# Expert-weight ring moved into the key-feature buffer, attention and expert loops merged per engine, and the last tiles written by a plain scatter

A Trainium2 kernel in raw Bass, reviewed for correctness before it was run.

## The reference

~~~python
import numpy as np
import jax
import jax.numpy as jnp
def _softmax(x, axis=-1):
    return jax.nn.softmax(x, axis=axis)
def _gelu(x):
    return jax.nn.gelu(x, approximate=True)
def _silu(x):
    return jax.nn.silu(x)
def _sigmoid(x):
    return jax.nn.sigmoid(x)
def _layernorm(x, axis=-1, eps=1e-05):
    m = jnp.mean(x, axis=axis, keepdims=True)
    v = jnp.var(x, axis=axis, keepdims=True)
    return (x - m) / jnp.sqrt(v + eps)
def _scatter_add(tgt, idx, src, axis=0):
    return tgt.at[idx].add(src)
def _segment_sum(src, seg, n):
    return jax.ops.segment_sum(src, seg, n)
kernel_name = 'mk_prb_d1_jaxref_r8_f8fe02'
def setup_inputs(seed: int=0):
    np.random.seed(seed)
    _w = jnp.asarray
    def _L0_attn_setup():
        import jax, jax.numpy as jnp
        import numpy as np
        B, N, D = (2, 1024, 128)
        H = 16
        HD = D // H
        EPS = 1e-06
        def _feature_map(a):
            return jax.nn.elu(a) + 1.0
        key = jax.random.key(seed)
        ks = jax.random.split(key, 5)
        scale = 1.0 / np.sqrt(D)
        return {'x': jax.random.normal(ks[0], (B, N, D), dtype=jnp.float32), 'Wq': jax.random.normal(ks[1], (D, D), dtype=jnp.float32) * scale, 'Wk': jax.random.normal(ks[2], (D, D), dtype=jnp.float32) * scale, 'Wv': jax.random.normal(ks[3], (D, D), dtype=jnp.float32) * scale, 'Wo': jax.random.normal(ks[4], (D, D), dtype=jnp.float32) * scale}
    _L0_attn_in = _L0_attn_setup()
    def _L0_ffn_setup():
        import jax, jax.numpy as jnp
        import numpy as np
        E, D, F = (8, 128, 512)
        B, S = (4, 256)
        def _layernorm(x, g, b, eps=1e-05):
            mu = jnp.mean(x, axis=-1, keepdims=True)
            var = jnp.var(x, axis=-1, keepdims=True)
            return (x - mu) * jax.lax.rsqrt(var + eps) * g + b
        key = jax.random.key(seed)
        ks = jax.random.split(key, 5)
        return {'input_features': jax.random.normal(ks[0], (B, S, D), jnp.float32), 'centroids': jax.random.normal(ks[1], (E, D), jnp.float32) * 0.1, 'ln_g': jnp.ones((E, D), jnp.float32), 'ln_b': jnp.zeros((E, D), jnp.float32), 'w1': jax.random.normal(ks[2], (E, F, D), jnp.float32) * (1.0 / np.sqrt(D).astype(np.float32)), 'b1': jnp.zeros((E, F), jnp.float32), 'w2': jax.random.normal(ks[3], (E, D, F), jnp.float32) * (1.0 / np.sqrt(F).astype(np.float32)), 'b2': jnp.zeros((E, D), jnp.float32)}
    _L0_ffn_in = _L0_ffn_setup()
    _d = {'L0_attn_x': _L0_attn_in['x'], 'L0_attn_Wq': _L0_attn_in['Wq'], 'L0_attn_Wk': _L0_attn_in['Wk'], 'L0_attn_Wv': _L0_attn_in['Wv'], 'L0_attn_Wo': _L0_attn_in['Wo'], 'L0_ffn_centroids': _L0_ffn_in['centroids'], 'L0_ffn_ln_g': _L0_ffn_in['ln_g'], 'L0_ffn_ln_b': _L0_ffn_in['ln_b'], 'L0_ffn_w1': _L0_ffn_in['w1'], 'L0_ffn_b1': _L0_ffn_in['b1'], 'L0_ffn_w2': _L0_ffn_in['w2'], 'L0_ffn_b2': _L0_ffn_in['b2']}
    _x0 = _d['L0_attn_x']
    _d['L0_attn_x'] = jax.random.normal(jax.random.fold_in(jax.random.key(seed), 1), (16, 256, 128), dtype=_x0.dtype)
    del _x0
    return _d
def reference(L0_attn_x, L0_attn_Wq, L0_attn_Wk, L0_attn_Wv, L0_attn_Wo, L0_ffn_centroids, L0_ffn_ln_g, L0_ffn_ln_b, L0_ffn_w1, L0_ffn_b1, L0_ffn_w2, L0_ffn_b2):
    def _L0_attn_ref(x, Wq, Wk, Wv, Wo):
        import jax, jax.numpy as jnp
        import numpy as np
        B, N, D = (2, 1024, 128)
        H = 16
        HD = D // H
        EPS = 1e-06
        def _feature_map(a):
            return jax.nn.elu(a) + 1.0
        b, n, d = x.shape
        q = _feature_map((x @ Wq.T).reshape(b, n, H, HD))
        k = _feature_map((x @ Wk.T).reshape(b, n, H, HD))
        v = (x @ Wv.T).reshape(b, n, H, HD)
        kv = jnp.einsum('bnhd,bnhm->bhdm', k, v)
        k_sum = k.sum(axis=1)
        numerator = jnp.einsum('bnhd,bhdm->bnhm', q, kv)
        denominator = jnp.einsum('bnhd,bhd->bnh', q, k_sum)[..., None]
        out = numerator / (denominator + EPS)
        out = out.reshape(b, n, d)
        return out @ Wo.T
    def _L0_ffn_ref(input_features, centroids, ln_g, ln_b, w1, b1, w2, b2):
        import jax, jax.numpy as jnp
        import numpy as np
        E, D, F = (8, 128, 512)
        B, S = (4, 256)
        def _layernorm(x, g, b, eps=1e-05):
            mu = jnp.mean(x, axis=-1, keepdims=True)
            var = jnp.var(x, axis=-1, keepdims=True)
            return (x - mu) * jax.lax.rsqrt(var + eps) * g + b
        Bf, Sf, Df = input_features.shape
        x = input_features.reshape(-1, Df)
        aff = x @ centroids.T
        assign = jnp.argmax(aff, axis=1)
        order = jnp.argsort(assign)
        xs = x[order]
        es = assign[order]
        alpha = jax.nn.sigmoid(jnp.take_along_axis(aff[order], es[:, None], axis=1))
        nE = centroids.shape[0]
        y = jnp.zeros_like(xs)
        for e in range(nE):
            h = _layernorm(xs, ln_g[e], ln_b[e])
            h = jax.nn.relu(h @ w1[e].T + b1[e])
            ye = xs + h @ w2[e].T + b2[e]
            y = y + jnp.where((es == e)[:, None], ye, 0.0)
        out_sorted = alpha * y + (1.0 - alpha) * xs
        inv = jnp.argsort(order)
        return out_sorted[inv].reshape(Bf, Sf, Df)
    x = L0_attn_x
    xn = _layernorm(x, axis=-1)
    x = x + _L0_attn_ref(xn, L0_attn_Wq, L0_attn_Wk, L0_attn_Wv, L0_attn_Wo) + _L0_ffn_ref(xn, L0_ffn_centroids, L0_ffn_ln_g, L0_ffn_ln_b, L0_ffn_w1, L0_ffn_b1, L0_ffn_w2, L0_ffn_b2)
    return x
_drawn_inputs = setup_inputs
def setup_inputs(seed=0):
    import zlib
    import numpy as np
    out = dict(_drawn_inputs(seed))
    spreads = {'L0_ffn_ln_g': (1.0, 0.2),
     'L0_ffn_ln_b': (0.0, 0.276),
     'L0_ffn_b1': (0.0, 0.284),
     'L0_ffn_b2': (0.0, 0.1)}
    factors = {'L0_attn_Wq': 7.135, 'L0_attn_Wk': 3.773}
    for name, (base, spread) in spreads.items():
        noise = np.random.default_rng([zlib.crc32(name.encode()), seed]).standard_normal(out[name].shape)
        drawn = base * np.exp(spread * noise) if base else spread * noise
        out[name] = jnp.asarray(drawn.astype(out[name].dtype))
    for name, factor in factors.items():
        out[name] = (out[name] * factor).astype(out[name].dtype)
    return out
~~~

## The kernel before

This version passed the check below.

Parts that the change does not touch are left out, as marked.

~~~python
import concourse.bass as bass
from concourse import mybir
from contextlib import ExitStack
def linear_attention_and_routed_experts(
    nc, x_dram, wq_dram, wk_dram, wv_dram, wo_dram, cent_dram, g_dram, b_dram, w1_dram, b1_dram, w2_dram, b2_dram, out_dram,
):
    f32, bf16, f16, i32 = mybir.dt.float32, mybir.dt.bfloat16, mybir.dt.float16, mybir.dt.int32
    ALU = mybir.AluOpType
    ACT = mybir.ActivationFunctionType
    AX = mybir.AxisListType
    P = 128
    NB, NS, D = x_dram.shape
    NTOK = NB * NS
    NT = NTOK // P
    TB = NS // P
    _, FC, E = b1_dram.shape
    F = FC * P
    H = 16
    HD = D // H
    KVW = D + H
    NSTEP = NT + E - 1
    ZW = D + 4
    AT_C, AT_ALPHA = D, D + 1
    EPS_LN, EPS_ATT = 1e-5, 1e-6
    CHUNK = (0, 8, 20, 32)
    NCH = len(CHUNK) - 1
    TC = 12
    X_FIRST = 4
    TG = 4
    XN_ACT = (3, 2, 1)
    CHOOSE = (0, 16, 28, 32)
    STORES = 4
    NG = NT // TG
    LAG = 1
    V_BANKS = 3
    K_BANKS = 4
    TOKENS_AT = 10
    KV_PER_BANK = 3
    AHEAD = 4
    W1_RING = 4
    PARTS = 4
    TH = NT // PARTS
    PER_WORD = 3
    TURN = 3
    FFN_AT = NB + 1
    G_LATE, G_EVERY = 6, 3
    PIECES = 8
    TP = NT // PIECES
    TO_TILES = 1.5 * P * 2.0 ** 23
    WORDS = NSTEP // PER_WORD
    assert D == P and TB == 2 and NSTEP == WORDS * PER_WORD and 8 * NT <= 256 and E == 8
    x_t = x_dram.rearrange("b (p j) d -> p b j d", p=P)
    out_t = out_dram.rearrange("b (p j) d -> p b j d", p=P)
    z_dram = nc.dram_tensor("z_rows", (NTOK, ZW), f32, kind="Internal").ap()
    z_t = z_dram.rearrange("(b p j) d -> p b j d", p=P, j=TB)
    out_rows = out_dram.rearrange("b n d -> (b n) d")
    ctx = ExitStack()
    with ctx:
        def sb(name, shape, dt=f32):
            return ctx.enter_context(nc.sbuf_tensor(name, shape, dt))
        def sem(name):
            return ctx.enter_context(nc.semaphore(name))
        bank = [ctx.enter_context(nc.psum_tensor(f"bank{i}", [P, 512], f32)) for i in range(8)]
        RANKS, TOKENS, KV = 7, 7, (5, 6, 4, 5, 6, 4)
        ZT, HT = 0, 5
        wq, wk, wo = (sb(n, [P, D]) for n in ("wq", "wk", "wo"))
        cent_wv = sb("cent_wv", [P, E + D])
        ln_g, ln_b = sb("ln_g", [P, E]), sb("ln_b", [P, E])
        w1_now = sb("w1_now", [P, W1_RING, F])
        w2 = sb("w2", [P, E * FC * D])
        b1 = sb("b1", [P, FC, E])
        b2 = sb("b2", [P, E * D])
        ident = sb("ident", [P, P])
        head_mask = sb("head_mask", [P, KVW])
        before = sb("before", [P, P], bf16)
        ones = sb("ones", [P, P], bf16)
        lane_neg = sb("lane_neg", [P, P, NT], f16)
        lane_row = sb("lane_row", [P, P], bf16)
# ... lines 79 to 115 left out
        tile_val = sb("tile_val", [P, NT, NT], f16)
        token_at = sb("token_at", [P, NT], i32)
        starts = sb("starts", [P, E - 1])
        past = sb("past", [P, NSTEP, E - 1])
        ex_f, row_pos, row_ex, own = (sb(n, [P, NSTEP]) for n in ("ex_f", "row_pos", "row_ex", "own"))
        code = sb("code", [1, NSTEP])
        code_p = sb("code_p", [1, NSTEP])
        word_f, word = sb("word_f", [1, WORDS]), sb("word", [1, WORDS], i32)
        v_all = sb("v_all", [P, NT, E + KVW])
        feat_k = sb("feat_k", [P, NT, D])
        kv_all = sb("kv_all", [P, NB, KVW])
        k_neg, k_exp = sb("k_neg", [P, 2, TB * P]), sb("k_exp", [P, K_BANKS, TB * P])
        q_neg, q_exp = k_neg, k_exp
        feat_q = sb("feat_q", [P, 2, TB * P])
        den, rden = sb("den", [P, TB, H]), sb("rden", [P, TB, H])
        heads = sb("heads", [P, 2, TB, D])
        headsT = sb("headsT", [P, 2, TB * P])
        scaled = sb("scaled", [P, TURN, D])
        rowsT = xn
        zT = sb("zT", [P, 2, P])
        hT = sb("hT", [P, 2, F])
        weight = sb("weight", [P, 2, 1])
        y_own = sb("y_own", [P, 2, D])
        x_first_in = sem("x_first_in")
        x_in = [sem(f"x_in{c}") for c in range(NCH)]
        cent_wv_in, small_in, bias_in, attw_in, w2_in = (sem(n) for n in ("cent_wv_in", "small_in", "bias_in", "attw_in", "w2_in"))
        w1_in = [sem(f"w1_in{i}") for i in range(W1_RING)]
        z_out = sem("z_out")
        gather_in = [sem(f"gather_in{i}") for i in range(AHEAD)]
        base_out = sem("base_out")
        y_out = sem("y_out")
        const_step, const_ready, ident_ready = sem("const_step"), sem("const_ready"), sem("ident_ready")
        aug_ready, rows_ready, lane_full, starts_full = (
            sem(n) for n in ("aug_ready", "rows_ready", "lane_full", "starts_full"))
        stat_done, chain, var_ready, std_ready = sem("stat_done"), sem("chain"), sem("var_ready"), sem("std_ready")
        xn_by_dve, xn_by_act, rstd_ready = sem("xn_by_dve"), sem("xn_by_act"), sem("rstd_ready")
        xt_done, xnT_ready = sem("xt_done"), sem("xnT_ready")
        route, max_ready, sig_exp, chosen_ready, meta_ready = (
            sem(n) for n in ("route", "max_ready", "sig_exp", "chosen_ready", "meta_ready"))
        ranks_done, tok_done, index_ready, expert_ready = (sem(n) for n in ("ranks_done", "tok_done", "index_ready", "expert_ready"))
        lane_ready, tile_val_ready, own_ready = sem("lane_ready"), sem("tile_val_ready"), sem("own_ready")
        v_done, v_copied = sem("v_done"), sem("v_copied")
        k_done, k_neg_ready, k_exp_ready, k_summed, kv_done, kv_ready = (
            sem(n) for n in ("k_done", "k_neg_ready", "k_exp_ready", "k_summed", "kv_done", "kv_ready"))
# ... lines 160 to 168 left out
        def wait_for(eng, s, n):
            if n > 0:
                eng.wait_ge(s, n)
        def hidden_bank(s):
            return 3 - s % 2
        def y_bank(s):
            return 7 - s % 2
        def q_bank(b):
            return bank[1 if b % 2 else 3]
        def num_bank(b):
            return bank[4 if b % 2 else 7]
        def out_bank(b):
            return bank[1 if b == NB - 1 else 2 if b % 2 else 6]
        def one(v, i):
            return v[:, bass.ds(i, 1), 0:D].rearrange("p a d -> p (a d)")
        class Steps:
            def __init__(self, eng):
                self.eng, self.loaded = eng, {}
            def word(self, s):
                w = s // PER_WORD
                if w not in self.loaded:
                    self.loaded[w] = self.eng.value_load(word[0:1, w:w + 1], min_val=0, max_val=256 ** PER_WORD - 1)
                return self.loaded[w], 8 * (s % PER_WORD)
            def expert(self, s):
                v, at = self.word(s)
                return (v >> at) & 7 if at else v & 7
# ... lines 195 to 198 left out
        def _(sp):
# ... lines 200 to 203 left out
            for c in range(NCH):
                load_x(X_FIRST if c == 0 else CHUNK[c], CHUNK[c + 1]).then_inc(x_in[c], 16)
            sp.dma_start(cent_wv[:, 0:E], cent_dram).then_inc(cent_wv_in, 16)
            sp.dma_start(cent_wv[:, E:E + D], wv_dram).then_inc(cent_wv_in, 16)
            for dst, src in ((wk, wk_dram), (wq, wq_dram), (wo, wo_dram)):
                sp.dma_start(dst[:, :], src).then_inc(attw_in, 16)
            for dst, src in ((ln_g, g_dram), (ln_b, b_dram)):
                sp.dma_start(dst[:, :], src).then_inc(small_in, 16)
            sp.dma_start(b1[:, :, :], b1_dram).then_inc(bias_in, 16)
            sp.dma_start(b2[:, :], b2_dram.rearrange("e d -> (e d)").partition_broadcast(P)).then_inc(bias_in, 16)
            sp.dma_start(w2[:, :], w2_dram).then_inc(w2_in, 16)
            sp.wait_ge(aug_ready, 2)
            sp.wait_ge(meta_ready, 2)
            sp.wait_ge(xn_by_act, NG)
            sp.wait_ge(xn_by_dve, NG)
            for c in range(STORES):
                pairs = slice(c * NB // STORES, (c + 1) * NB // STORES)
                part = slice(c * NT // STORES, (c + 1) * NT // STORES)
                sp.dma_start(z_t[:, pairs, :, :], xn[:, part, :].rearrange("p (b j) d -> p b j d", j=TB)).then_inc(z_out, 16)
            def fetch_w1(s):
                e = steps.expert(s)
                wait_for(sp, h_done, s - W1_RING + 1)
                sp.dma_start(w1_now[:, s % W1_RING, :], w1_dram[:, bass.ds(e * F, F)]).then_inc(w1_in[s % W1_RING], 16)
            def store_base(c):
                part = slice(c * TP, (c + 1) * TP)
                sp.wait_ge(base_ready, (c + 1) * TP // TB)
                sp.dma_start(out_t[:, c * TP // TB:(c + 1) * TP // TB, :, :],
                             x[:, part, :].rearrange("p (b j) d -> p b j d", j=TB)).then_inc(base_out, 16)
            sp.wait_ge(expert_ready, 1)
            steps = Steps(sp)
            for s in range(W1_RING):
                fetch_w1(s)
            for c in range(PIECES - 1):
                store_base(c)
            for s in range(W1_RING, W1_RING + 2):
                fetch_w1(s)
            store_base(PIECES - 1)
            for s in range(W1_RING + 2, NSTEP):
                fetch_w1(s)
            sp.wait_ge(base_out, 16 * PIECES)
            sp.wait_ge(y_out, 16 * NT)
        @block.gpsimd
        def _(pool):
            g = nc.gpsimd
            fine = {"allow_small_or_imprecise_dtypes": True}
            g.iota(lane_row[:, :], pattern=[[-1, P]], base=0, channel_multiplier=0, **fine).then_inc(rows_ready, 1)
            g.iota(start_row[:, :], pattern=[[P, NT]], base=0, channel_multiplier=0, **fine).then_inc(rows_ready, 1)
            g.memset(ident[:, :], 0.0).then_inc(const_step, 1)
            g.memset(head_mask[:, :], 1.0).then_inc(const_step, 1)
            g.memset(before[:, :], 1.0).then_inc(const_step, 1)
            pool.wait_ge(const_step, 3)
            g.affine_select(out=ident[:, :], in_=ident[:, :], compare_op=ALU.not_equal, fill=1.0, base=0,
                            pattern=[[-1, P]], channel_multiplier=1).then_inc(ident_ready, 1)
            for col, shape in ((head_mask[:, 0:D], [0, HD]), (head_mask[:, D:KVW], [0, 1])):
                pat = [[-HD, H], shape]
                v = col.rearrange("p (h j) -> p h j", h=H)
                g.affine_select(out=v, in_=v, compare_op=ALU.is_ge, fill=0.0, base=0,
                                pattern=pat, channel_multiplier=1).then_inc(const_step, 1)
            pool.wait_ge(const_step, 5)
            for col, shape in ((head_mask[:, 0:D], [0, HD]), (head_mask[:, D:KVW], [0, 1])):
                v = col.rearrange("p (h j) -> p h j", h=H)
# ... lines 265 to 272 left out
            g.iota(token_no[:, :], pattern=[[NS, NB], [1, TB]], base=-(NTOK // 2), channel_multiplier=TB, **fine).then_inc(const_ready, 1)
            g.iota(reach[:, :, :], pattern=[[P, NSTEP], [-P, E - 1]], base=0, channel_multiplier=0, **fine).then_inc(const_ready, 1)
            g.iota(step_8[:, :], pattern=[[8, NSTEP]], base=0, channel_multiplier=0, **fine).then_inc(const_ready, 1)
            g.iota(step_pos[:, :], pattern=[[P, NSTEP]], base=0, channel_multiplier=1, **fine).then_inc(const_ready, 1)
            for j in range(PER_WORD):
                g.memset(place_in_word[:, j:j + 1], float(256 ** j)).then_inc(const_ready, 1)
            g.memset(v_all[:, :, E + D:E + KVW], 1.0).then_inc(aug_ready, 1)
            g.memset(xn[:, :, AT_ALPHA + 1:ZW], 0.0).then_inc(aug_ready, 1)
            def gather(t):
                wait_for(pool, gather_in[t % AHEAD], 16 * (t // AHEAD))
                g.indirect_dma_start(
                    out=rows[:, t, :], out_offset=None, in_=z_dram,
                    in_offset=bass.IndirectOffsetOnAxis(ap=token_at[:, t:t + 1], axis=0),
                ).then_inc(gather_in[t % AHEAD], 16)
            def scatter(t):
                pool.wait_ge(y_ready, min(t + E, NSTEP))
                g.indirect_dma_start(
                    out=out_rows, out_offset=bass.IndirectOffsetOnAxis(ap=token_at[:, t:t + 1], axis=0),
                    in_=rows[:, t, 0:D], in_offset=None, compute_op=ALU.add,
                ).then_inc(y_out, 16)
            for b in range(NB):
                pool.wait_ge(k_exp_ready, b + 1)
                two = feat_k[:, TB * b:TB * (b + 1), :].rearrange("p j d -> p (j d)")
                g.tensor_tensor(two, two, k_exp[:, b % K_BANKS, :], ALU.add).then_inc(k_summed, 1)
            pool.wait_ge(z_out, 16 * STORES)
            pool.wait_ge(index_ready, 1)
            gather(0)
            gathers = iter(range(1, NT))
            for b in range(NB):
                pool.wait_ge(q_done, b + 1)
                gather(next(gathers))
            pool.wait_ge(num_done, NB)
            gather(next(gathers))
            for s in range(NT - G_LATE - NB - 2):
                pool.wait_ge(h_done, s + 1)
                gather(next(gathers))
            pool.wait_ge(base_out, 16 * PIECES)
            for t in range(NT):
                scatter(t)
                if t % G_EVERY == 1 and t // G_EVERY < G_LATE:
                    gather(next(gathers))
        @block.scalar
        def _(act):
            a = nc.scalar
            def sqrt_of(c):
                part = slice(CHUNK[c], CHUNK[c + 1])
                act.wait_ge(var_ready, c + 1)
                a.activation(std[:, :, part], var_e[:, :, part], ACT.Sqrt).then_inc(std_ready, 1)
            def copy_xnT(gr):
                act.wait_ge(xt_done, gr + 1)
                a.activation(xnT[:, gr * TG * P:(gr + 1) * TG * P], bank[gr % 2][:, :], ACT.Copy).then_inc(xnT_ready, 1)
            def normalise(gr):
                act.wait_ge(rstd_ready, chunk_of(gr * TG) + 1)
                for t in range(gr * TG, gr * TG + XN_ACT[chunk_of(gr * TG)]):
                    last = a.activation(xn[:, t, 0:D], x[:, t, :], ACT.Identity, bias=shift[:, t:t + 1], scale=rstd[:, 0, t:t + 1])
                last.then_inc(xn_by_act, 1)
            def expand_lanes():
                act.wait_ge(rows_ready, 1)
                a.activation(lane_neg[:, :, :], lane_row[:, :].unsqueeze(2).to_broadcast([P, P, NT]), ACT.Copy).then_inc(lane_full, 1)
            def copy_v(b):
                act.wait_ge(v_done, b + 1)
                a.activation(v_all[:, TB * b:TB * (b + 1), 0:E + D],
                             bank[2 + b % V_BANKS][:, 0:TB * (E + D)].rearrange("p (j d) -> p j d", j=TB), ACT.Copy).then_inc(v_copied, 1)
            act.wait_ge(rows_ready, 1)
            a.activation(warm[:, :], lane_row[:, 0:1], ACT.Sqrt)
            expand_lanes()
# ... lines 339 to 348 left out
            for gr in range(2, NG + LAG):
# ... lines 350 to 356 left out
                for j in range(TG // TB):
                    copy_v((gr - LAG) * TG // TB + j)
            act.wait_ge(max_ready, len(CHOOSE) - 1)
            a.activation(alpha_e[:, :], aff_max[:, :], ACT.Exp, scale=-1.0).then_inc(sig_exp, 1)
            def exp_of_k(b):
                part, neg = b % K_BANKS, b % 2
                act.wait_ge(k_done, b + 1)
                wait_for(act, k_summed, b - K_BANKS + 1)
                a.activation(k_neg[:, neg, :], bank[part][:, 0:TB * P], ACT.Relu, scale=-1.0).then_inc(k_neg_ready, 1)
                a.activation(feat_k[:, TB * b:TB * (b + 1), :].rearrange("p j d -> p (j d)"), bank[part][:, 0:TB * P], ACT.Relu)
                act.wait_ge(k_neg_ready, b + 1)
                a.activation(k_exp[:, part, :], k_neg[:, neg, :], ACT.Exp, scale=-1.0).then_inc(k_exp_ready, 1)
            for b in range(NB):
                exp_of_k(b)
            def exp_of_q(b, par):
                act.wait_ge(q_done, b + 1)
                wait_for(act, q_ready, b - 1)
                a.activation(q_neg[:, par, :], q_bank(b)[:, 0:TB * P], ACT.Relu, scale=-1.0).then_inc(q_neg_ready, 1)
                act.wait_ge(q_neg_ready, b + 1)
                a.activation(q_exp[:, par, :], q_neg[:, par, :], ACT.Exp, scale=-1.0).then_inc(q_exp_ready, 1)
            def copy_headsT(b, par):
                act.wait_ge(ht_done, b + 1)
                a.activation(headsT[:, par, :], bank[HT][:, 0:TB * P], ACT.Copy).then_inc(ht_copied, 1)
            def hidden(s, par, e):
                act.wait_ge(h_done, s + 1)
                for c in range(FC):
                    last = a.activation(hT[:, par, c * P:(c + 1) * P], bank[hidden_bank(s)][:, c * P:(c + 1) * P], ACT.Relu,
                                        bias=b1[:, c, bass.ds(e, 1)])
                last.then_inc(h_ready, 1)
            def copy_rowsT(t):
                act.wait_ge(turn_done, t + 1)
                a.activation(rowsT[:, t, 0:D], bank[ZT][:, 0:P], ACT.Copy).then_inc(rowsT_ready, 1)
            act.wait_ge(k_summed, NB - 2)
            for j in range(FFN_AT):
                s = j - FFN_AT
                if j < NB:
                    exp_of_q(j, j % 2)
                if s >= -2:
                    copy_rowsT(s + 2)
                if 0 <= j - 2:
                    copy_headsT(j - 2, j % 2)
            act.wait_ge(bias_in, 16 * 2)
            act.wait_ge(expert_ready, 1)
            steps = Steps(act)
            for s in range(NSTEP):
                if s + 2 < NT:
                    copy_rowsT(s + 2)
                hidden(s, s % 2, steps.expert(s))
                if s + FFN_AT - 2 < NB:
                    copy_headsT(s + FFN_AT - 2, (s + FFN_AT) % 2)
        @block.tensor
        def _(pe):
            t_ = nc.tensor
            pe.wait_ge(ident_ready, 1)
            def transpose_x(gr):
                pe.wait_ge(xn_by_dve, gr + 1)
                pe.wait_ge(xn_by_act, gr + 1)
                wait_for(pe, xnT_ready, gr - 1)
                for j in range(TG):
                    last = t_.transpose(bank[gr % 2][:, j * P:(j + 1) * P], xn[:, gr * TG + j, 0:D], ident[:, :])
                last.then_inc(xt_done, 1)
            def values(b):
                pe.wait_ge(xnT_ready, TB * b // TG + 1)
                wait_for(pe, v_copied, b - V_BANKS + 1)
                for j in range(TB):
                    t = TB * b + j
                    last = t_.matmul(bank[2 + b % V_BANKS][:, j * (E + D):(j + 1) * (E + D)], xnT[:, t * P:(t + 1) * P], cent_wv[:, :],
                                     start=True, stop=True)
                last.then_inc(v_done, 1)
            for gr in range(NG):
                transpose_x(gr)
# ... lines 428 to 434 left out
            def ranks():
# ... lines 436 to 438 left out
                t_.matmul(bank[RANKS][:, 0:E * NT], before[:, :], hot, start=True, stop=True)
                t_.matmul(bank[RANKS][:, E * NT:2 * E * NT], ones[:, :], hot, start=True, stop=True).then_inc(ranks_done, 1)
            def tokens():
                pe.wait_ge(tile_val_ready, 1)
                for t in range(NT):
                    if t % TH == 0:
                        pe.wait_ge(lane_ready, t // TH + 1)
                    last = t_.matmul(bank[TOKENS][:, 0:NT], lane_hot[:, :, t], tile_val[:, :, t],
                                     start=(t == 0), stop=(t == NT - 1))
                last.then_inc(tok_done, 1)
            def project_k(b):
                pe.wait_ge(xnT_ready, NG)
# ... lines 451 to 453 left out
                for j in range(TB):
                    t = TB * b + j
                    last = t_.matmul(bank[b % K_BANKS][:, j * P:(j + 1) * P], xnT[:, t * P:(t + 1) * P], wk[:, :], start=True, stop=True)
                last.then_inc(k_done, 1)
            def keys_values(b):
                pe.wait_ge(k_summed, b + 1)
                wait_for(pe, kv_ready, (b // KV_PER_BANK - len(KV) // 2 + 1) * KV_PER_BANK)
                at = b % KV_PER_BANK * KVW
                for j in range(TB):
                    last = t_.matmul(bank[KV[b // KV_PER_BANK]][:, at:at + KVW], feat_k[:, TB * b + j, :], v_all[:, TB * b + j, E:E + KVW],
                                     start=(j == 0), stop=(j == TB - 1))
                last.then_inc(kv_done, 1)
            def project_q(b):
                wait_for(pe, q_ready, b - 1)
                t_.matmul(q_bank(b)[:, 0:TB * P], wq[:, :], xnT[:, b * (TB * P):(b + 1) * (TB * P)], start=True, stop=True)\
                  .then_inc(q_done, 1)
            def num(b, par):
                pe.wait_ge(q_ready, b + 1)
                pe.wait_ge(kv_ready, NB)
# ... lines 473 to 475 left out
                for j in range(TB):
                    mm = t_.matmul(num_bank(b)[:, j * KVW:(j + 1) * KVW], feat_q[:, par, j * P:(j + 1) * P], kv_all[:, b, :],
                                   start=True, stop=True)
                mm.then_inc(num_done, 1)
            def turn_heads(b, par):
                pe.wait_ge(heads_ready, b + 1)
                wait_for(pe, ht_copied, b)
                for j in range(TB):
                    mm = t_.transpose(bank[HT][:, j * P:(j + 1) * P], heads[:, par, j, :], ident[:, :])
                mm.then_inc(ht_done, 1)
            def out_project(b, par):
                pe.wait_ge(ht_copied, b + 1)
                wait_for(pe, base_ready, b - 1)
                for j in range(TB):
                    mm = t_.matmul(out_bank(b)[:, j * D:(j + 1) * D], headsT[:, par, j * P:(j + 1) * P], wo[:, :],
                                   start=True, stop=True)
                mm.then_inc(att_done, 1)
            def turn_rows(t):
                pe.wait_ge(scaled_ready, t + 1)
                wait_for(pe, rowsT_ready, t)
                t_.transpose(bank[ZT][:, 0:P], scaled[:, t % TURN, :], ident[:, :]).then_inc(turn_done, 1)
            def hidden(s, par):
                pe.wait_ge(zt_ready, s + 1)
                pe.wait_ge(w1_in[s % W1_RING], 16 * (s // W1_RING + 1))
                if s == 1:
                    pe.wait_ge(base_ready, NB - 2)
                for c in range(FC):
                    last = t_.matmul(bank[hidden_bank(s)][:, c * P:(c + 1) * P], w1_now[:, s % W1_RING, c * P:(c + 1) * P], zT[:, par, :],
                                     start=True, stop=True)
                last.then_inc(h_done, 1)
            def second(s, par, e):
                pe.wait_ge(h_ready, s + 1)
                wait_for(pe, y_own_ready, s - 1)
                if s == 0:
                    pe.wait_ge(heads_ready, NB - 1)
                if s == 1:
                    pe.wait_ge(base_ready, NB - 1)
                for c in range(FC):
                    last = t_.matmul(bank[y_bank(s)][:, 0:D], hT[:, par, c * P:(c + 1) * P],
                                     w2[:, bass.ds(e * (FC * D) + c * D, D)], start=(c == 0), stop=(c == FC - 1))
                last.then_inc(y_done, 1)
            pe.wait_ge(attw_in, 16 * 3)
            pe.wait_ge(aug_ready, 1)
            for b in range(K_BANKS):
                project_k(b)
            ranks()
            for b in range(NB - 1):
                if b + K_BANKS < NB:
                    project_k(b + K_BANKS)
                keys_values(b)
                if b == TOKENS_AT:
                    tokens()
            pe.wait_ge(k_exp_ready, NB)
            project_q(0)
            keys_values(NB - 1)
            for j in range(1, FFN_AT):
                s = j - FFN_AT
                if j < NB:
                    project_q(j)
                if s >= -2:
                    turn_rows(s + 2)
                num(j - 1, (j - 1) % 2)
                if j >= 2:
                    turn_heads(j - 2, j % 2)
                if j >= 3:
                    out_project(j - 3, (j - 3) % 2)
            pe.wait_ge(w2_in, 16)
            pe.wait_ge(expert_ready, 1)
            steps = Steps(pe)
            for s in range(NSTEP + 1):
                j = s + FFN_AT
                if s + 2 < NT:
                    turn_rows(s + 2)
                if s < NSTEP:
                    hidden(s, s % 2)
                if j - 2 < NB:
                    turn_heads(j - 2, j % 2)
                if s >= 1:
                    second(s - 1, (s - 1) % 2, steps.expert(s - 1))
                if j - 3 < NB:
                    out_project(j - 3, (j - 3) % 2)
        @block.vector
        def _(dve):
            v_ = nc.vector
            def statistics(c):
                if c < NCH:
                    dve.wait_ge(x_in[c] if c else x_first_in, 16)
                    for t in range(CHUNK[c], CHUNK[c + 1]):
                        if t == X_FIRST:
# ... lines 565 to 575 left out
            def moments(c, filling):
# ... lines 577 to 587 left out
                v_.tensor_scalar(var_e[:, 0, part], var, 1.0, EPS_LN, ALU.mult, ALU.add)
                v_.tensor_scalar(var_e[:, 1, part], var, 1.0 + EPS_LN, EPS_LN * EPS_LN, ALU.mult, ALU.add).then_inc(var_ready, 1)
            def rsqrts(c, filling):
                part = slice(CHUNK[c], CHUNK[c + 1])
# ... lines 592 to 637 left out
            def choose(c):
# ... lines 639 to 651 left out
                if c == len(CHOOSE) - 2:
                    last.then_inc(chosen_ready, 1)
            def weights():
                dve.wait_ge(sig_exp, 1)
# ... lines 656 to 677 left out
            def slot_tokens():
                dve.wait_ge(tok_done, 1)
                v_.tensor_scalar(token_at[:, :], bank[TOKENS][:, 0:NT], float(NTOK // 2), None, ALU.add).then_inc(index_ready, 1)
            def staircase():
                dve.wait_ge(const_ready, 14)
                then(v_.tensor_scalar(starts[:, :], upto[:, NT:(E - 1) * NT + 1:NT], float(NTOK - 1), None, ALU.min))
                then(v_.tensor_tensor(past[:, :, :], reach[:, :, :], starts[:, :].unsqueeze(1).to_broadcast([P, NSTEP, E - 1]), ALU.is_gt))
                v_.tensor_reduce(ex_f[:, :], past[:, :, :], AX.X, ALU.add).then_inc(own_ready, 1)
            def words():
                dve.wait_ge(own_ready, 1)
# ... lines 688 to 691 left out
                then(v_.tensor_reduce(word_f[:, :], code_p[:, :].rearrange("p (w j) -> p w j", j=PER_WORD), AX.X, ALU.add))
                v_.tensor_copy(word[:, :], word_f[:, :]).then_inc(expert_ready, 1)
            def owners():
                then(v_.scalar_tensor_tensor(row_pos[:, :], ex_f[:, :], -float(P), step_pos[:, :], ALU.mult, ALU.add))
# ... lines 696 to 708 left out
            def mask_kv(g):
                some = slice(g * KV_PER_BANK, min((g + 1) * KV_PER_BANK, NB))
                n = some.stop - some.start
                dve.wait_ge(kv_done, some.stop)
                v_.tensor_tensor(kv_all[:, some, :], bank[KV[g]][:, 0:n * KVW].rearrange("p (b c) -> p b c", c=KVW),
                                 head_mask[:, :].unsqueeze(1).to_broadcast([P, n, KVW]), ALU.mult).then_inc(kv_ready, n)
# ... lines 715 to 727 left out
            mask_kv(5)
            def scale(t):
                dve.wait_ge(gather_in[t % AHEAD], 16 * (t // AHEAD + 1))
                wait_for(dve, turn_done, t - TURN + 1)
                v_.tensor_scalar(scaled[:, t % TURN, :], rows[:, t, 0:D], rows[:, t, AT_C:AT_C + 1], None, ALU.mult).then_inc(scaled_ready, 1)
            def features_q(b, par):
                dve.wait_ge(q_exp_ready, b + 1)
                wait_for(dve, num_done, b - 1)
                v_.scalar_tensor_tensor(feat_q[:, par, :], q_bank(b)[:, 0:TB * P], 0.0, q_exp[:, par, :], ALU.max, ALU.add)\
                  .then_inc(q_ready, 1)
            def divide(b, par, between):
                dve.wait_ge(num_done, b + 1)
                nd = num_bank(b)[:, 0:TB * KVW].rearrange("p (j c) -> p j c", j=TB)
                v_.tensor_scalar(den[:, :, :], nd[:, :, D:KVW], EPS_ATT, None, ALU.add).then_inc(den_ready, 1)
                between()
                dve.wait_ge(den_ready, b + 1)
# ... lines 744 to 746 left out
                v_.tensor_tensor(heads[:, par, :, :].rearrange("p j (h m) -> p j h m", h=H),
                                 nd[:, :, 0:D].rearrange("p j (h m) -> p j h m", h=H),
                                 rden[:, :, :].unsqueeze(3).to_broadcast([P, TB, H, HD]), ALU.mult).then_inc(heads_ready, 1)
            def add_attention(b):
                dve.wait_ge(att_done, b + 1)
                two = x[:, b * TB:(b + 1) * TB, :]
                v_.tensor_tensor(two, out_bank(b)[:, 0:TB * D].rearrange("p (j d) -> p j d", j=TB), two, ALU.add).then_inc(base_ready, 1)
            def turned(s, par, e, tile):
                dve.wait_ge(rowsT_ready, min(s + 1, NT))
                wait_for(dve, h_done, s - 1)
                v_.tensor_scalar(zT[:, par, :], one(rowsT, tile), ln_g[:, bass.ds(e, 1)], ln_b[:, bass.ds(e, 1)],
                                 ALU.mult, ALU.add).then_inc(zt_ready, 1)
            def result(s, par, e, tile):
                dve.wait_ge(y_done, s + 1)
                v_.tensor_tensor(weight[:, par, :], own[:, s:s + 1], rows[:, bass.ds(tile, 1), AT_ALPHA:AT_ALPHA + 1].rearrange("p a d -> p (a d)"),
                                 ALU.mult).then_inc(weight_ready, 1)
                v_.tensor_tensor(y_own[:, par, :], bank[y_bank(s)][:, 0:D], b2[:, bass.ds(e * D, D)], ALU.add).then_inc(y_own_ready, 1)
            def accumulate(s, par, tile):
                dve.wait_ge(weight_ready, s + 1)
                dve.wait_ge(y_own_ready, s + 1)
                wait_for(dve, y_ready, s)
                v_.scalar_tensor_tensor(one(rows, tile), y_own[:, par, :], weight[:, par, :], one(rows, tile), ALU.mult, ALU.add)\
                  .then_inc(y_ready, 1)
            def nothing_between():
                pass
            def attention(j):
                q = (lambda: features_q(j, j % 2)) if j < NB else nothing_between
                if 0 <= j - 1 < NB:
                    divide(j - 1, (j - 1) % 2, q)
                else:
                    q()
            for j in range(FFN_AT - 1):
                s = j - FFN_AT
                attention(j)
                if s + TURN >= 0:
                    scale(s + TURN)
                if j >= 3:
                    add_attention(j - 3)
            dve.wait_ge(small_in, 16 * 2)
            dve.wait_ge(bias_in, 16 * 2)
            dve.wait_ge(own_ready, 2)
            steps = Steps(dve)
            for s in range(-1, NSTEP + 2):
                j = s + FFN_AT
                if s >= 2:
                    result(s - 2, s % 2, steps.expert(s - 2), steps.tile(s - 2))
                attention(j)
                if s >= 2:
                    accumulate(s - 2, s % 2, steps.tile(s - 2))
                if s + 1 < NSTEP:
                    turned(s + 1, (s + 1) % 2, steps.expert(s + 1), steps.tile(s + 1))
                if s + TURN < NT:
                    scale(s + TURN)
                if j - 3 < NB:
                    add_attention(j - 3)
def kernel(L0_attn_x, L0_attn_Wq, L0_attn_Wk, L0_attn_Wv, L0_attn_Wo, L0_ffn_centroids, L0_ffn_ln_g, L0_ffn_ln_b,
           L0_ffn_w1, L0_ffn_b1, L0_ffn_w2, L0_ffn_b2):
    import numpy as np
    import concourse.bacc as bacc
    from concourse.bass_utils import run_bass_kernel_spmd
    P = 128
    x = np.ascontiguousarray(L0_attn_x)
    w1, b1, w2 = (np.asarray(v) for v in (L0_ffn_w1, L0_ffn_b1, L0_ffn_w2))
    E, F, D = w1.shape
    C = F // P
# ... lines 812 to 823 left out
    for name, a in laid.items():
        a = np.ascontiguousarray(a)
        arrays["in_" + name] = a
        args.append(nc.dram_tensor("in_" + name, a.shape, mybir.dt.from_np(a.dtype), kind="ExternalInput").ap())
    args.append(nc.dram_tensor("out", x.shape, mybir.dt.from_np(x.dtype), kind="ExternalOutput").ap())
# ... lines 829 to 832 left out
~~~

## The change

The change deepens the `w1` prefetch ring to eight slots by reusing `feat_k` once the key/value products are done. It folds each engine's attention loop and expert loop into one loop over `j`, so the two phases overlap by one more trip, and it issues row gathers earlier. For the last three tiles the stored base rows are gathered back and added on the Vector engine, so those tiles leave by a plain scatter instead of a slower accumulating one at the tail.

~~~diff
--- before.py
+++ after.py
@@ -36,15 +36,19 @@
     K_BANKS = 4
     TOKENS_AT = 10
     KV_PER_BANK = 3
     AHEAD = 4
-    W1_RING = 4
+    W1_RING = 8
     PARTS = 4
     TH = NT // PARTS
     PER_WORD = 3
     TURN = 3
-    FFN_AT = NB + 1
-    G_LATE, G_EVERY = 6, 3
+    LOOK = 3
+    FFN_AT = NB
+    G_TWO = (2, 5, 8, 11, 14)
+    S_TWO = (3, 6)
+    LATE = 3
+    LATE_AT = 20
     PIECES = 8
     TP = NT // PIECES
     TO_TILES = 1.5 * P * 2.0 ** 23
     WORDS = NSTEP // PER_WORD
@@ -65,9 +69,8 @@
         ZT, HT = 0, 5
         wq, wk, wo = (sb(n, [P, D]) for n in ("wq", "wk", "wo"))
         cent_wv = sb("cent_wv", [P, E + D])
         ln_g, ln_b = sb("ln_g", [P, E]), sb("ln_b", [P, E])
-        w1_now = sb("w1_now", [P, W1_RING, F])
         w2 = sb("w2", [P, E * FC * D])
         b1 = sb("b1", [P, FC, E])
         b2 = sb("b2", [P, E * D])
         ident = sb("ident", [P, P])
@@ -122,15 +125,17 @@
         code_p = sb("code_p", [1, NSTEP])
         word_f, word = sb("word_f", [1, WORDS]), sb("word", [1, WORDS], i32)
         v_all = sb("v_all", [P, NT, E + KVW])
         feat_k = sb("feat_k", [P, NT, D])
+        w1_now = feat_k
         kv_all = sb("kv_all", [P, NB, KVW])
         k_neg, k_exp = sb("k_neg", [P, 2, TB * P]), sb("k_exp", [P, K_BANKS, TB * P])
         q_neg, q_exp = k_neg, k_exp
         feat_q = sb("feat_q", [P, 2, TB * P])
         den, rden = sb("den", [P, TB, H]), sb("rden", [P, TB, H])
         heads = sb("heads", [P, 2, TB, D])
         headsT = sb("headsT", [P, 2, TB * P])
+        base_late = sb("base_late", [P, LATE, D])
         scaled = sb("scaled", [P, TURN, D])
         rowsT = xn
         zT = sb("zT", [P, 2, P])
         hT = sb("hT", [P, 2, F])
@@ -141,8 +146,10 @@
         cent_wv_in, small_in, bias_in, attw_in, w2_in = (sem(n) for n in ("cent_wv_in", "small_in", "bias_in", "attw_in", "w2_in"))
         w1_in = [sem(f"w1_in{i}") for i in range(W1_RING)]
         z_out = sem("z_out")
         gather_in = [sem(f"gather_in{i}") for i in range(AHEAD)]
+        base_in = [sem(f"base_in{i}") for i in range(LATE)]
+        late_ready = sem("late_ready")
         base_out = sem("base_out")
         y_out = sem("y_out")
         const_step, const_ready, ident_ready = sem("const_step"), sem("const_ready"), sem("ident_ready")
         aug_ready, rows_ready, lane_full, starts_full = (
@@ -177,9 +184,11 @@
             return bank[1 if b % 2 else 3]
         def num_bank(b):
             return bank[4 if b % 2 else 7]
         def out_bank(b):
-            return bank[1 if b == NB - 1 else 2 if b % 2 else 6]
+            return bank[{NB - 2: 1, NB - 1: 4}.get(b, 2 if b % 2 else 6)]
+        def w1_place(s):
+            return w1_now[:, s % W1_RING * FC:(s % W1_RING + 1) * FC, :]
         def one(v, i):
             return v[:, bass.ds(i, 1), 0:D].rearrange("p a d -> p (a d)")
         class Steps:
             def __init__(self, eng):
@@ -222,24 +231,22 @@
                 sp.dma_start(z_t[:, pairs, :, :], xn[:, part, :].rearrange("p (b j) d -> p b j d", j=TB)).then_inc(z_out, 16)
             def fetch_w1(s):
                 e = steps.expert(s)
                 wait_for(sp, h_done, s - W1_RING + 1)
-                sp.dma_start(w1_now[:, s % W1_RING, :], w1_dram[:, bass.ds(e * F, F)]).then_inc(w1_in[s % W1_RING], 16)
+                sp.dma_start(w1_place(s).rearrange("p c d -> p (c d)"), w1_dram[:, bass.ds(e * F, F)]).then_inc(w1_in[s % W1_RING], 16)
             def store_base(c):
                 part = slice(c * TP, (c + 1) * TP)
                 sp.wait_ge(base_ready, (c + 1) * TP // TB)
                 sp.dma_start(out_t[:, c * TP // TB:(c + 1) * TP // TB, :, :],
                              x[:, part, :].rearrange("p (b j) d -> p b j d", j=TB)).then_inc(base_out, 16)
             sp.wait_ge(expert_ready, 1)
+            sp.wait_ge(kv_done, NB)
             steps = Steps(sp)
             for s in range(W1_RING):
                 fetch_w1(s)
-            for c in range(PIECES - 1):
+            for c in range(PIECES):
                 store_base(c)
-            for s in range(W1_RING, W1_RING + 2):
-                fetch_w1(s)
-            store_base(PIECES - 1)
-            for s in range(W1_RING + 2, NSTEP):
+            for s in range(W1_RING, NSTEP):
                 fetch_w1(s)
             sp.wait_ge(base_out, 16 * PIECES)
             sp.wait_ge(y_out, 16 * NT)
         @block.gpsimd
@@ -283,13 +290,24 @@
                 g.indirect_dma_start(
                     out=rows[:, t, :], out_offset=None, in_=z_dram,
                     in_offset=bass.IndirectOffsetOnAxis(ap=token_at[:, t:t + 1], axis=0),
                 ).then_inc(gather_in[t % AHEAD], 16)
-            def scatter(t):
+            def gather_base(i):
+                g.indirect_dma_start(
+                    out=base_late[:, i, :], out_offset=None, in_=out_rows,
+                    in_offset=bass.IndirectOffsetOnAxis(ap=token_at[:, NT - LATE + i:NT - LATE + i + 1], axis=0),
+                ).then_inc(base_in[i], 16)
+            def scatter_added(t):
                 pool.wait_ge(y_ready, min(t + E, NSTEP))
                 g.indirect_dma_start(
                     out=out_rows, out_offset=bass.IndirectOffsetOnAxis(ap=token_at[:, t:t + 1], axis=0),
                     in_=rows[:, t, 0:D], in_offset=None, compute_op=ALU.add,
+                ).then_inc(y_out, 16)
+            def scatter_whole(t):
+                pool.wait_ge(y_ready, min(t + E, NSTEP))
+                g.indirect_dma_start(
+                    out=out_rows, out_offset=bass.IndirectOffsetOnAxis(ap=token_at[:, t:t + 1], axis=0),
+                    in_=rows[:, t, 0:D], in_offset=None,
                 ).then_inc(y_out, 16)
             for b in range(NB):
                 pool.wait_ge(k_exp_ready, b + 1)
                 two = feat_k[:, TB * b:TB * (b + 1), :].rearrange("p j d -> p (j d)")
@@ -300,18 +318,24 @@
             gathers = iter(range(1, NT))
             for b in range(NB):
                 pool.wait_ge(q_done, b + 1)
                 gather(next(gathers))
-            pool.wait_ge(num_done, NB)
-            gather(next(gathers))
-            for s in range(NT - G_LATE - NB - 2):
+                if b in G_TWO:
+                    pool.wait_ge(num_done, b)
+                    gather(next(gathers))
+            for s in range(E):
                 pool.wait_ge(h_done, s + 1)
                 gather(next(gathers))
+                if s in S_TWO:
+                    pool.wait_ge(turn_done, s + LOOK + 2)
+                    gather(next(gathers))
             pool.wait_ge(base_out, 16 * PIECES)
-            for t in range(NT):
-                scatter(t)
-                if t % G_EVERY == 1 and t // G_EVERY < G_LATE:
-                    gather(next(gathers))
+            for t in range(NT - LATE):
+                scatter_added(t)
+                if 0 <= t - LATE_AT < LATE:
+                    gather_base(t - LATE_AT)
+            for t in range(NT - LATE, NT):
+                scatter_whole(t)
         @block.scalar
         def _(act):
             a = nc.scalar
             def sqrt_of(c):
@@ -386,25 +410,22 @@
             def copy_rowsT(t):
                 act.wait_ge(turn_done, t + 1)
                 a.activation(rowsT[:, t, 0:D], bank[ZT][:, 0:P], ACT.Copy).then_inc(rowsT_ready, 1)
             act.wait_ge(k_summed, NB - 2)
-            for j in range(FFN_AT):
+            act.wait_ge(bias_in, 16 * 2)
+            act.wait_ge(expert_ready, 1)
+            steps = Steps(act)
+            steps.word(0)
+            for j in range(FFN_AT + NSTEP):
                 s = j - FFN_AT
                 if j < NB:
                     exp_of_q(j, j % 2)
-                if s >= -2:
-                    copy_rowsT(s + 2)
-                if 0 <= j - 2:
+                if 0 <= s + LOOK < NT:
+                    copy_rowsT(s + LOOK)
+                if s >= 0:
+                    hidden(s, s % 2, steps.expert(s))
+                if 0 <= j - 2 < NB:
                     copy_headsT(j - 2, j % 2)
-            act.wait_ge(bias_in, 16 * 2)
-            act.wait_ge(expert_ready, 1)
-            steps = Steps(act)
-            for s in range(NSTEP):
-                if s + 2 < NT:
-                    copy_rowsT(s + 2)
-                hidden(s, s % 2, steps.expert(s))
-                if s + FFN_AT - 2 < NB:
-                    copy_headsT(s + FFN_AT - 2, (s + FFN_AT) % 2)
         @block.tensor
         def _(pe):
             t_ = nc.tensor
             pe.wait_ge(ident_ready, 1)
@@ -499,18 +520,18 @@
                 pe.wait_ge(w1_in[s % W1_RING], 16 * (s // W1_RING + 1))
                 if s == 1:
                     pe.wait_ge(base_ready, NB - 2)
                 for c in range(FC):
-                    last = t_.matmul(bank[hidden_bank(s)][:, c * P:(c + 1) * P], w1_now[:, s % W1_RING, c * P:(c + 1) * P], zT[:, par, :],
+                    last = t_.matmul(bank[hidden_bank(s)][:, c * P:(c + 1) * P], w1_now[:, s % W1_RING * FC + c, :], zT[:, par, :],
                                      start=True, stop=True)
                 last.then_inc(h_done, 1)
             def second(s, par, e):
                 pe.wait_ge(h_ready, s + 1)
                 wait_for(pe, y_own_ready, s - 1)
                 if s == 0:
                     pe.wait_ge(heads_ready, NB - 1)
                 if s == 1:
-                    pe.wait_ge(base_ready, NB - 1)
+                    pe.wait_ge(base_ready, NB - 3)
                 for c in range(FC):
                     last = t_.matmul(bank[y_bank(s)][:, 0:D], hT[:, par, c * P:(c + 1) * P],
                                      w2[:, bass.ds(e * (FC * D) + c * D, D)], start=(c == 0), stop=(c == FC - 1))
                 last.then_inc(y_done, 1)
@@ -527,33 +548,27 @@
                     tokens()
             pe.wait_ge(k_exp_ready, NB)
             project_q(0)
             keys_values(NB - 1)
-            for j in range(1, FFN_AT):
+            pe.wait_ge(expert_ready, 1)
+            steps = Steps(pe)
+            steps.word(0)
+            pe.wait_ge(w2_in, 16)
+            for j in range(1, FFN_AT + NSTEP + 1):
                 s = j - FFN_AT
                 if j < NB:
                     project_q(j)
-                if s >= -2:
-                    turn_rows(s + 2)
-                num(j - 1, (j - 1) % 2)
-                if j >= 2:
-                    turn_heads(j - 2, j % 2)
-                if j >= 3:
-                    out_project(j - 3, (j - 3) % 2)
-            pe.wait_ge(w2_in, 16)
-            pe.wait_ge(expert_ready, 1)
-            steps = Steps(pe)
-            for s in range(NSTEP + 1):
-                j = s + FFN_AT
-                if s + 2 < NT:
-                    turn_rows(s + 2)
-                if s < NSTEP:
+                if 0 <= s + LOOK < NT:
+                    turn_rows(s + LOOK)
+                if 0 <= s < NSTEP:
                     hidden(s, s % 2)
-                if j - 2 < NB:
+                if j - 1 < NB:
+                    num(j - 1, (j - 1) % 2)
+                if 0 <= j - 2 < NB:
                     turn_heads(j - 2, j % 2)
                 if s >= 1:
                     second(s - 1, (s - 1) % 2, steps.expert(s - 1))
-                if j - 3 < NB:
+                if 0 <= j - 3 < NB:
                     out_project(j - 3, (j - 3) % 2)
         @block.vector
         def _(dve):
             v_ = nc.vector
@@ -764,8 +779,10 @@
             def accumulate(s, par, tile):
                 dve.wait_ge(weight_ready, s + 1)
                 dve.wait_ge(y_own_ready, s + 1)
                 wait_for(dve, y_ready, s)
+                if s >= NT - LATE:
+                    dve.wait_ge(late_ready, LATE)
                 v_.scalar_tensor_tensor(one(rows, tile), y_own[:, par, :], weight[:, par, :], one(rows, tile), ALU.mult, ALU.add)\
                   .then_inc(y_ready, 1)
             def nothing_between():
                 pass
@@ -774,32 +791,33 @@
                 if 0 <= j - 1 < NB:
                     divide(j - 1, (j - 1) % 2, q)
                 else:
                     q()
-            for j in range(FFN_AT - 1):
-                s = j - FFN_AT
-                attention(j)
-                if s + TURN >= 0:
-                    scale(s + TURN)
-                if j >= 3:
-                    add_attention(j - 3)
+            def add_base(i):
+                t = NT - LATE + i
+                dve.wait_ge(base_in[i], 16)
+                v_.tensor_tensor(rows[:, t, 0:D], rows[:, t, 0:D], base_late[:, i, :], ALU.add).then_inc(late_ready, 1)
             dve.wait_ge(small_in, 16 * 2)
             dve.wait_ge(bias_in, 16 * 2)
             dve.wait_ge(own_ready, 2)
             steps = Steps(dve)
-            for s in range(-1, NSTEP + 2):
-                j = s + FFN_AT
+            steps.word(0)
+            for j in range(FFN_AT + NSTEP + 2):
+                s = j - FFN_AT
                 if s >= 2:
                     result(s - 2, s % 2, steps.expert(s - 2), steps.tile(s - 2))
                 attention(j)
                 if s >= 2:
                     accumulate(s - 2, s % 2, steps.tile(s - 2))
-                if s + 1 < NSTEP:
+                if 0 <= s + 1 < NSTEP:
                     turned(s + 1, (s + 1) % 2, steps.expert(s + 1), steps.tile(s + 1))
-                if s + TURN < NT:
-                    scale(s + TURN)
-                if j - 3 < NB:
+                if 0 <= s + LOOK + 2 < NT:
+                    scale(s + LOOK + 2)
+                if 0 <= j - 3 < NB:
                     add_attention(j - 3)
+                if s == NT - LATE:
+                    for i in range(LATE):
+                        add_base(i)
 def kernel(L0_attn_x, L0_attn_Wq, L0_attn_Wk, L0_attn_Wv, L0_attn_Wo, L0_ffn_centroids, L0_ffn_ln_g, L0_ffn_ln_b,
            L0_ffn_w1, L0_ffn_b1, L0_ffn_w2, L0_ffn_b2):
     import numpy as np
     import concourse.bacc as bacc
~~~

## The check

The check is the build for the chip, then a run in the instruction-level simulator with its race detector on. The run must end, and the outputs must be finite and agree with the reference within bounds. The ways it can end:

A. it passes
B. a data race: two accesses to the same memory (SBUF, PSUM or DRAM) that nothing orders, a PSUM bank conflict among them
C. a semaphore race: a wait that different increments can meet, or an increment or clear that is not ordered with a wait and can change what the wait sees
D. deadlock or hang: instructions wait on each other for ever, whether the build finds the cycle, the simulator stops, or the run times out
E. NaN or inf turns up in an output or on the way
F. wrong values: finite, but they differ from the reference by more than the check allows
G. a read of memory that was never written or still holds another tile's data, or an access out of bounds
H. the build refuses the kernel: no space, an operand or instruction that the hardware rules do not allow, or a check of the builder such as low-precision accumulation
I. the chip stops the program with an error

## The review, before the run

Constants: NB=16, NT=32, E=8, NSTEP=39, FFN_AT=16, LATE=3, LATE_AT=20. On every engine `s = j - 16`.

**Least trusted: base gathers against `add_base`.**
- Pool runs `scatter_added(t)`, then for t = 20, 21, 22 `gather_base(t - LATE_AT)`. Each scatter first does `pool.wait_ge(y_ready, min(t + E, NSTEP))`, so `gather_base(0)`, `(1)` and `(2)` sit behind `y_ready` 28, 29 and 30.
- `y_ready` rises only in `accumulate`, once per step. `accumulate(s - 2)` runs in trip s, so trip s=29 runs `accumulate(27)` and leaves the count at 28.
- That same trip ends with `if s == NT - LATE: for i in range(LATE): add_base(i)`, and `add_base(i)` does `dve.wait_ge(base_in[i], 16)`.
- `add_base(0)` passes: count 28 releases `scatter_added(20)`, then `gather_base(0)`.
- `add_base(1)` needs `gather_base(1)`, queued on Pool behind `scatter_added(21)`, which waits for `y_ready` 29. Count 29 comes from `accumulate(28)` in trip s=30, later in the same Vector stream.
- Vector waits for Pool and Pool waits for Vector. Both streams are in order and no other increment reaches `y_ready` or `base_in[1]`. SP's final `y_out` wait never completes.
- For all three base gathers to be released by count 28, `LATE_AT + LATE - 1 + E <= 28`, so `LATE_AT` may be at most 18.

**Late data path otherwise.** Step s touches a tile no higher than s, so guarding `accumulate` with `late_ready` from s=29 is enough. `scale(29..31)` runs in trips 24 to 26, before `add_base` changes those rows. The alpha column lies outside `0:D`. The base is stored before the base gather, through `base_out`.

**`out_rows` in DRAM.** `gather_base` and `scatter_whole` can overlap accumulating scatters still in flight. Token indices form a permutation, so the real rows are disjoint. A detector treating indirect transfers as whole-tensor accesses could object, but overlapping scatters passed before.

**`w1_now = feat_k`.** Eight slots of four rows fill the 32 rows exactly. The readers, `keys_values`, are covered by `sp.wait_ge(kv_done, NB)`, and Pool's adds precede them through `k_summed`. Slot reuse waits for `h_done` at s-7, which means `hidden(s-8)` has finished.

**Gather counts.** One first gather, 16 plus 5 in the query loop, and 8 plus 2 afterwards make 32, so the iterator ends exactly. Each semaphore has one gather in flight. The `num_done` and `turn_done` pacing waits refer to PE trips that do not need the gather being held.

**PSUM banks.**
- `hidden(0)` uses bank 3 after `features_q(14)`, through `zt_ready`.
- `hidden(1)` uses bank 2 after `add_attention(13)`, through `base_ready` 14.
- `second(0)` uses bank 7 after `divide(14)`, through `heads_ready` 15.
- `second(1)` uses bank 6 after `add_attention(12)`, through `base_ready` 13.
- `out_project(14)` uses bank 1 after `features_q(15)`, which precedes `heads_ready` 15.
- `out_project(15)` uses bank 4 after `divide(15)`.

**Merged-loop ordering.** `scale(t)` at Vector j=t+11 needs `turn_rows(t-3)` at PE j=t+10. `turn_rows(t)` at PE j=t+13 needs `copy_rowsT(t-1)` at Scalar j=t+12. `store_base(7)` needs `add_attention(15)` at Vector j=18, and the eight prefetched slots cover that. No cycle appears through s=28.

**Early `expert_ready` waits.** The visible schedule puts the index work and `mask_kv` ahead of Vector's main loop, so Scalar and PE waiting earlier should close no cycle.

**Space and numerics.** `base_late` costs 1.5 KiB per partition and the old 8 KiB ring is gone. About eight semaphores are added, within the 256 on the core, of which some are reserved. Adding the base before the expert term only changes fp32 rounding.

Chances: A 3%, B 7%, C 1%, D 85%, E 0.5%, F 1%, G 1%, H 1%, I 0.5%.

Forecast: D

## The result

The version deadlocked.

~~~text
DeadlockException: Deadlock detected!
simulate(): machine quiescent with 7 timeline(s) still parked — deadlock:
  core 0 I-2319: parked on SemWait { wait: SyncWait { sync_type: semaphore, id: 180, ant_name: Some("h_done"), wait_mode: sem_ge_imm, wait_value: Some(32), wait_reg: None }, receive_overhead_ns: 4 }
  core 0 I-4468: parked on SemWait { wait: SyncWait { sync_type: semaphore, id: 179, ant_name: Some("zt_ready"), wait_mode: sem_ge_imm, wait_value: Some(32), wait_reg: None }, receive_overhead_ns: 12 }
  core 0 I-6737: parked on SemWait { wait: SyncWait { sync_type: semaphore, id: 123, ant_name: Some("base_in1"), wait_mode: sem_ge_imm, wait_value: Some(16), wait_reg: None }, receive_overhead_ns: 7 }
  core 0 I-6739: parked on DeviceAcquire { device: Engine { engine: DVE, component: WAIT_STAGE }, role: OTHER, parts: DeviceParts { mask: 65535, mode: 0 } }
  core 0 I-7179: parked on SemWait { wait: SyncWait { sync_type: semaphore, id: 127, ant_name: Some("y_out"), wait_mode: sem_ge_imm, wait_value: Some(512), wait_reg: None }, receive_overhead_ns: 0 }
  core 0 I-7714: parked on DeviceAcquire { device: Engine { engine: DVE, component: WAIT_STAGE }, role: OTHER, parts: DeviceParts { mask: 65535, mode: 0 } }
  core 0 I-876: parked on SemWait { wait: SyncWait { sync_type: semaphore, id: 185, ant_name: Some("y_ready"), wait_mode: sem_ge_imm, wait_value: Some(29), wait_reg: None }, receive_overhead_ns: 8 }
  Core 0: DVE waits for PL, PL waits for DVE.
  Core 0: DVE is stuck at I-6737 (TensorTensor, kernel.py:798): base_in1 (Sem123) is 0 and must be >= 16. PL I-880 (DMACopy, kernel.py:295) would add 16, but comes 3 instructions after I-876, where PL is stuck.
  Core 0: PL is stuck at I-876 (RegisterMove, just before kernel.py:301): y_ready (Sem185) is 28 and must be >= 29. DVE I-6760 (TensorScalarPtr, kernel.py:785) would add 1, but comes 8 instructions after I-6737, where DVE is stuck; 10 more instructions would add to it.
  Core 0: PE is stuck at I-4468 (EventSemaphore, just before kernel.py:524): zt_ready (Sem179) is 31 and must be >= 32. DVE I-6763 (TensorScalarPtr, kernel.py:772) would add 1, but comes 15 instructions after I-6737, where DVE is stuck; 7 more instructions would add to it.
  Core 0: SP is stuck at I-7179 (UnconditionalBranch, just after kernel.py:235): y_out (Sem127) is 336 and must be >= 512. PL I-877 (DMACopy, kernel.py:301) would add 16, but comes 1 instruction after I-876, where PL is stuck; 10 more instructions would add to it.
[cut]
~~~

## The repair

A later version passed the same check. Against the failing version:

~~~diff
--- before.py
+++ after.py
@@ -41,19 +41,19 @@
     PARTS = 4
     TH = NT // PARTS
     PER_WORD = 3
     TURN = 3
     LOOK = 3
     FFN_AT = NB
     G_TWO = (2, 5, 8, 11, 14)
     S_TWO = (3, 6)
     LATE = 3
-    LATE_AT = 20
+    LATE_AT = 14
     PIECES = 8
     TP = NT // PIECES
     TO_TILES = 1.5 * P * 2.0 ** 23
     WORDS = NSTEP // PER_WORD
     assert D == P and TB == 2 and NSTEP == WORDS * PER_WORD and 8 * NT <= 256 and E == 8
     x_t = x_dram.rearrange("b (p j) d -> p b j d", p=P)
     out_t = out_dram.rearrange("b (p j) d -> p b j d", p=P)
     z_dram = nc.dram_tensor("z_rows", (NTOK, ZW), f32, kind="Internal").ap()
     z_t = z_dram.rearrange("(b p j) d -> p b j d", p=P, j=TB)
~~~

## Why

The fault lies in three places: `LATE_AT = 20`, the Pool loop that issues the base gathers, and the Vector trip that consumes them. The arithmetic is NT = 32, E = 8, NSTEP = 39, FFN_AT = 16, LATE = 3.

**Pool, in code order.** `scatter_added(t)` begins with `pool.wait_ge(y_ready, min(t + E, NSTEP))`. `gather_base(t - LATE_AT)` follows it for t = 20, 21, 22. So `gather_base(0)`, `gather_base(1)` and `gather_base(2)` stand behind `y_ready` 28, 29 and 30.

**Vector, in code order.** `y_ready` rises by one in each `accumulate`, and trip s runs `accumulate(s - 2)`. In trip s = 29, `accumulate(27)` brings the count to 28, `turned(30)` brings `zt_ready` to 31, and `if s == NT - LATE:` then runs all three `add_base` calls. Each starts with `dve.wait_ge(base_in[i], 16)`. `accumulate(28)`, which makes the count 29, comes only in trip s = 30.

**How it stops.**
- Count 28 releases `scatter_added(20)` and then `gather_base(0)`, so `add_base(0)` passes.
- `add_base(1)` waits for `base_in[1]`. Only `gather_base(1)` raises it, and that sits behind Pool's wait for 29.
- Count 29 sits behind `add_base(1)`. Each engine has its waiter ahead of the instruction that the other one needs.

The tool reports exactly this pair: "base_in1 (Sem123) is 0 and must be >= 16" on DVE, and "y_ready (Sem185) is 28 and must be >= 29" on PL.

The remaining lines are consequences.
- `y_out` is 336, which is 21 × 16: scatters 0 to 20 have landed.
- `zt_ready` is 31, and `hidden(31)` on the Tensor engine waits for 32, which `turned(31)` would give in trip s = 30.
- The wait for `h_done` 32 fits the Scalar engine's `hidden(31)`, whose `act.wait_ge(h_done, s + 1)` asks for that count.

**The repair** has one functional line, `LATE_AT = 14`. The base gathers now follow scatters 14, 15 and 16, behind `y_ready` 22, 23 and 24. `accumulate(23)` reaches 24 in trip s = 25, four trips before `add_base` runs. Every `y_ready` increment that Pool needs for the three gathers now precedes the Vector wait on them, so the cycle is gone. This is a cure: no wait was weakened or removed. The gathers still come after `pool.wait_ge(base_out, 16 * PIECES)`, so they read rows whose base is already stored.

The rest of the change, namely the deeper `w1` ring in `feat_k`, the merged loops and the new bank choices, stayed as it was and has no part in this fault.

**What the count allows.** With `add_base` at the end of trip s = 29, the condition is `LATE_AT + LATE - 1 + E <= 28`, so 18 should also complete; not run. Moving `add_base` later while keeping 20 would not help; not run. `accumulate(29)` makes the count 30 but waits for `late_ready` 3, which needs `gather_base(2)`, which stands behind count 30.

The evidence does not say why 14 was taken rather than 15 to 18, or what it does to run time.

## On a chip

A chip would hang as well: both waits are real semaphore waits in in-order instruction streams, and no other increment can meet them. This rests on the code, and on the Trainium skill's page on debugging hangs, which lists an unsatisfiable set of semaphore waits among the causes. No run on a chip is shown.

## The review in hindsight

The review was right, in letter and in mechanism. The deciding step was to turn each wait into a count and set it against the trip that produces it: `gather_base(1)` behind `y_ready` 29, against trip s = 29, which "runs `accumulate(27)` and leaves the count at 28". It also foresaw that `add_base(0)` would pass and `add_base(1)` would block, as the tool reports, and that SP's `y_out` wait would never complete.

Its bound, that `LATE_AT` may be at most 18, agrees with the repaired value of 14. It left one thing unsaid: the cycle does not depend on `add_base` sitting in trip 29, because the `late_ready` guard in `accumulate(29)` closes a loop with `gather_base(2)` as well.

Its doubt about base gathers and plain scatters overlapping accumulating scatters could not be settled by the failing run, which completed one base gather and stopped before any plain scatter. The repaired version, which keeps those transfers, passed the same check.

## What to carry to other kernels

When a change makes an engine consume data that another engine fetches only after progress signals from the first, write the fetch's wait as a count and find the consumer's trip that produces that count. That increment must come earlier in the consumer's stream than the wait on the fetched data. Check every index of a small group: here index 0 passed and index 1 hung. Transfers queued behind an unrelated paced instruction, such as a scatter, inherit its wait.
